# A change to a kernel

A Trainium2 kernel in raw Bass. Each change is traced through the code before it is run; then its result is given, and at the end why.

## The inputs

From the reference program:

~~~python
kernel_name = 'mk_gnn_preln_d4_gnn_r64_111ab1'
~~~

The reference program's inputs, by name, type and shape:

~~~text
x: float32 [100000, 64]
src: int32 [50000]
dst: int32 [50000]
edge_type_16: int32 [50000]
L0_gnn_weight: float32 [16, 64, 64]
L1_gnn_Wl: float32 [3, 64, 64]
L1_gnn_Wr: float32 [3, 64, 64]
L1_gnn_b: float32 [3, 64]
L2_gnn_weight1: float32 [64, 64]
L2_gnn_weight2: float32 [64, 64]
L3_gnn_Wl1: float32 [128, 64]
L3_gnn_bl1: float32 [128]
L3_gnn_Wr1: float32 [128, 64]
L3_gnn_br1: float32 [128]
L3_gnn_att1: float32 [4, 32]
L3_gnn_bias1: float32 [128]
L3_gnn_Wl2: float32 [64, 128]
L3_gnn_bl2: float32 [64]
L3_gnn_Wr2: float32 [64, 128]
L3_gnn_br2: float32 [64]
L3_gnn_att2: float32 [1, 64]
L3_gnn_bias2: float32 [64]
~~~

## The kernel

This version passes the check below. Parts that the changes do not touch are left out, as marked.

~~~python
from contextlib import ExitStack
import numpy as np
import concourse.bass as bass
from concourse import mybir
ALU = mybir.AluOpType
ACT = mybir.ActivationFunctionType
F32 = mybir.dt.float32
F16 = mybir.dt.float16
BF16 = mybir.dt.bfloat16
I32 = mybir.dt.int32
AX_X = mybir.AxisListType.X
P = 128
N = 100000
E = 50000
D = 64
D2 = 2 * D
C = 28
CHUNKS = 14
TURNS = CHUNKS // 2
TILES = C * CHUNKS
ROWS = P * TILES
G4 = 4
GROUPS = C // G4
PC = 14
PCHUNKS = TILES // PC
NP_ = 125
NT = N // NP_
NC = 16
# ... lines 29 to 33 left out
HI = (N >> 8) + 1
# ... lines 35 to 58 left out
def build_program(nc, x, src, dst, etype, w0, wl, wr, wb, w1, w2, gwl1, gbl1, gwr1, gbr1, gatt1, gbias1,
                  gwl2, gbl2, gwr2, gbr2, gatt2, gbias2, out):
    with ExitStack() as ctx:
# ... lines 62 to 65 left out
        def rows(name, width=D):
            return dram(name, [P, TILES * width])
        def by_row(t, width=D):
# ... lines 69 to 87 left out
        first_seg, last_seg, first_tail = edges("first_seg"), edges("last_seg"), edges("first_tail")
        inv_in, rs_in, rs_src, rs_dst = edges("inv_in"), edges("rs_in"), edges("rs_src"), edges("rs_dst")
        etf = edges("etf")
        tmp = edges("tmp")
        srci, dsti = edges("srci", I32), edges("dsti", I32)
        srcq, dstq = edges("srcq", I32), edges("dstq", I32)
        EE = sb("EE", [P, 3 * HEADS, TILES])
# ... lines 95 to 97 left out
        HH = sb("HH", [P, 2, C * D2])
        R = sb("R", [P, 2, C * D2])
        O = sb("O", [P, 2, C * D2])
        PG = sb("PG", [P, 2, PC * D])
        AT = sb("AT", [P, 2, 512])
        SX = sb("SX", [P, 2, 1024])
        XC = sb("XC", [P, C * D])
        SQ = sb("SQ", [P, C * D])
# ... lines 106 to 110 left out
        iota_h = sb("iota_h", [P, HI + 1], F16)
        relc = sb("relc", [P, RELS // 2])
        ones = sb("ones", [3, P], BF16)
        zeroh = sb("zeroh", [P, 512], F16)
# ... lines 115 to 132 left out
        CARRY = sb("CARRY", [P, P])
# ... lines 134 to 138 left out
        PS = ctx.enter_context(nc.psum_tensor("PS", [P, 8, 512], F32))
# ... lines 140 to 149 left out
        s_xn = [sem(f"node_rows_loaded{j}") for j in range(7)]
        s_nvars, s_ndevs, s_nscales = sem("node_variances"), sem("node_deviations"), sem("node_scales")
        s_nh, s_nunit, s_nput, s_nadd = sem("node_h_halves"), sem("node_units_made"), sem("node_units_put"), sem("node_rows_added")
        s_nout = [sem(f"node_rows_stored{j}") for j in range(3)]
        s_rscaled = sem("second_operands_scaled")
        s_hot2, s_counted, s_deg = sem("source_one_hots_made"), sem("sources_counted"), sem("out_degree_step")
# ... lines 156 to 181 left out
        s_turned, s_copied = sem("groups_transposed"), sem("transposed_copied")
        s_mult, s_out = sem("groups_multiplied"), sem("products_copied")
        s_ready, s_done = sem("chunk_ready"), sem("chunk_done")
        s_carry = sem("carry_multiplied")
# ... lines 186 to 213 left out
        CD = C * D
        ALL = GROUPS * CHUNKS
        def edge_units(v):
            made = [("step0", v), ("back2", v - 3)], [("step1", v - 1), ("sum", v - 1), ("back1", v - 2)], [("step2", v - 2), ("back0", v - 1)]
# ... lines 218 to 220 left out
        EDGE_RING = 3
# ... lines 222 to 230 left out
        ident16, types16 = zeroh[:, 512 - P:], tmp[:].bitcast(F16)[:, 0:TILES]
# ... lines 232 to 235 left out
        for i in range(CHUNKS + 2):
            NORMS += [("table0", i - 2)] * (0 <= i - 2 < CHUNKS) + [("h", i + 1)] * (i + 1 < CHUNKS) + [("lone3", i - 1)] * (0 <= i - 1 < CHUNKS)
        NORM_AT = {norm: n for n, norm in enumerate(NORMS)}
# ... lines 239 to 245 stand in the diff
        spare = EE[:].rearrange("p k t -> p (k t)")
        homes = [t[:, NW:NW + NW4] for t in upper] + [spare[:, 4 * NW:4 * NW + NW4], flat[2][:, 400:400 + NW4], flat[2][:, 900:900 + NW4],
                                                      W0[:].rearrange("p j f -> p (j f)")[:, 0:NW4]]
# ... lines 249 to 261 stand in the diff
                         [flat[2][:, k * 512:k * 512 + NW4] for k in range(2)]],
                        [[flat[1][0:NP_, 5 * NW + (5 * b + k) * NC:5 * NW + (5 * b + k + 1) * NC] for k in range(5)] for b in range(2)])
        NSTATS = tmp[0:NP_, 0:6 * NC].rearrange("p (c k) -> p c k", k=6)
# ... lines 265 to 270 stand in the diff
        def early_units(t):
            return node_units(t - 2, 0, EARLY_GROUPS)
        RSTATS = flat[2][:, 0:6 * C].rearrange("p (c k) -> p c k", k=6)
        RLN = [flat[2][:, (6 + k) * C:(7 + k) * C] for k in range(6)]
        RNORMS = len(NORMS)
        by_feature = lambda t: t.rearrange("p (f t) -> p f t", t=C)
# ... lines 277 to 286 stand in the diff
        def slots_at(at):
            return range(-(-at * NSLOTS // (4 * CHUNKS)), -(-(at + 1) * NSLOTS // (4 * CHUNKS)))
        FEATS_AT_ONCE = 8
        INFO_LEFT = TILES - 56
        SP_KEEPS = range(2, 22)
        def kept_rows(turn):
            by_sp = turn in SP_KEEPS
            return (s_pst_sp if by_sp else s_pst)[turn % 2], 16 * sum((at in SP_KEEPS) == by_sp for at in range(turn % 2, turn + 1, 2))
        HOT_COLS = 7
        HOT_BATCHES = TILES // HOT_COLS // 4
        HOT_P = [SX[:].bitcast(F16)[:, b, 0:HOT_COLS * P].rearrange("p (j n) -> p j n", n=P) for b in range(2)]
        HOT_T = [XB[:].bitcast(F16)[:, b, 0:HOT_COLS * TILES].rearrange("p (j n) -> p j n", n=TILES) for b in range(2)]
        HOT_AT = [flat[3][:, b * 2 * HOT_COLS:(b + 1) * 2 * HOT_COLS].rearrange("p (f j) -> p f j", f=2) for b in range(2)]
        SRC_P, SRC_T = EE[:, 8, :], EE[:, 9, :]
        MASKED = [SX[:].rearrange("p b n -> p (b n)"), EE[:, 6:, :].rearrange("p k t -> p (k t)")[:, 0:2048]]
        LAST_PARTS = ((0, 3 * G4), (3 * G4, 2 * G4), (5 * G4, 2 * G4))
# ... lines 303 to 308 stand in the diff
                before[phase, name] = counts.get(name, 0)
                counts[name] = counts.get(name, 0) + n
        plan("prep", patch=16, carry=1, ln=1)
        LAYERS = [f"layer{k}" for k in range(4)]
        for k, layer in enumerate(LAYERS):
            normed = k >= 2
            plan(layer, ld=TURNS * 16, res=normed * TURNS * 16, st=(1 + normed) * TURNS * 16, tot=TURNS * 16, gath=TURNS * 16 * G4,
                 scan=CHUNKS, ready=GROUPS * CHUNKS + 1, group=GROUPS * CHUNKS + 1, done=(CHUNKS + len(LAST_PARTS)) * normed, ln=normed, carry=1,
# ... lines 317 to 328 left out
        SUM_LAG = 2
# ... lines 330 to 333 left out
        XL = [t.rearrange("p b n -> p (b n)") for t in (G[:], XB[:])]
# ... lines 335 to 337 left out
        def chunk(t, c, width):
            return t[:, bass.ds(c * width, width)]
        def over(ap, n):
            return ap.unsqueeze(2).broadcast_to([ap.shape[0], ap.shape[1], n])
        def cut(ap, n=D):
            return ap.rearrange("p (m n) -> p m n", n=n)
        def paired(eng, turns, body, start=0):
            with eng.Fori(start, turns) as it:
                for b in range(2):
                    body(2 * it + b, it, b)
# ... lines 348 to 358 left out
        def _(sp):
# ... lines 360 to 364 left out
            for to, of, loaded in ((dsti, dst, s_dst), (srci, src, s_in), (tmp[:].bitcast(I32), etype, s_in)):
                for first, end in ((0, EVEN), (EVEN, FULL)):
                    sp.dma_start(to[first:end, :], of[first * TILES:end * TILES].rearrange("(p t) -> p t", t=TILES)).then_inc(loaded, 16)
                sp.dma_start(to[FULL:P, 0:REST], of[FULL * TILES:E].rearrange("(p t) -> p t", p=1)).then_inc(loaded, 16)
# ... lines 369 to 386 left out
            def load_x(i):
# ... lines 388 to 390 left out
                sp.dma_start(XS[k], chunk(xsrc, i, CD)).then_inc(s_x[k], 16)
            def load_xd(i):
                for b in range(2):
                    sp.wait_ge(*kept_rows(PCHUNKS + 2 * i + b))
                sp.dma_start(XD, chunk(xdst, i, CD)).then_inc(s_xd, 16)
            def keep(name, to, i, of):
                sp.dma_start(chunk(to, i, CD), of).then_inc(s_kept[name][i % 2], 16)
# ... lines 398 to 401 left out
            for i in range(CHUNKS + 2):
# ... lines 403 to 424 left out
                if 0 <= chained < CHUNKS:
                    sp.wait_ge(s_added, chained + 1)
                    sp.dma_start(chunk(resid[0], chained, CD), XD).then_inc(s_kept_res, 16)
            for name in s_kept:
                for b in range(2):
                    sp.wait_ge(s_kept[name][b], 16 * TURNS)
# ... lines 431 to 433 left out
            sp.dma_start(states_l2[ROWS:ROWS + 1, :], XC[0:1, 0:D]).then_inc(s_lone, 16)
# ... lines 435 to 437 left out
            def products_out(phase):
                def wait(i, b):
                    sp.wait_ge(s_out, before[phase, "group"] + AHEAD + GROUPS * (i + 1))
# ... lines 441 to 443 left out
                    sp.wait_ge(s_done, before[phase, "done"] + 1 + i)
                return wait
            def patched(phase, n):
# ... lines 447 to 453 stand in the diff
            def early_nodes(t):
# ... lines 455 to 462 stand in the diff
                def right_in(i, b):
                    sp.dma_start(cut(HH[:, b, :], D2)[:, :, D:], cut(chunk(table[k], i, CD))).then_inc(s_ld[b], 16)
                def residual_in(i, b):
                    sp.dma_start(XB[:, b, :], chunk(resid[k - 2], i, CD)).then_inc(s_res[b], 16)
                def states_out(i, b):
                    sp.dma_start(chunk(table[k + 1], i, CD), O[:, b, 0:CD]).then_inc(s_st[b], 16)
                    if normed:
                        sp.dma_start(chunk(resid[k - 1], i, CD), XB[:, b, :]).then_inc(s_st[b], 16)
                def stored(b, turns):
                    sp.wait_ge(s_st[b], before[layer, "st"] + 16 * kept * turns)
                def body(i, b, last_it, first=False, more=True):
                    sp.wait_ge(s_scan, before[layer, "scan"] + 1 + i)
                    sp.dma_start(chunk(total[k + 1], i, CD), R[:, b, 0:CD]).then_inc(s_tot[b], 16)
                    if normed and not first:
                        sp.wait_ge(s_done, before[layer, "done"] + i)
                        states_out(i - 1, 1 - b)
                    if more:
                        sp.wait_ge(s_copied, before[layer, "group"] + GROUPS * (i + 1))
                        right_in(i + 2, b)
                    if not normed:
                        sp.wait_ge(s_out, before[layer, "group"] + AHEAD + GROUPS * (i + 1))
                        states_out(i, b)
                    elif not first and not (isinstance(i, int) and i == CHUNKS - 1):
                        stored(1 - b, last_it + 1)
                        residual_in(i + 1, 1 - b)
                for b in range(2):
# ... lines 489 to 513 stand in the diff
                    sp.wait_ge(s_tot[b], before[layer, "tot"] + 16 * (TURNS + 1))
                    stored(b, TURNS)
                if k == 3:
                    for j in range(3):
                        sp.wait_ge(s_nout[j], 16 * len(range(j, EARLY, 3)))
# ... lines 519 to 522 left out
            def att1_states(i, b):
                sp.dma_start(XB[:, b, :], chunk(table[4], i * (-1) + (CHUNKS - 1), CD)).then_inc(s_ld[b], 16)
            def att1_turn(i, it, b, more=True):
# ... lines 526 to 529 left out
                sp.dma_start(chunk(xl1, i * (-1) + (CHUNKS - 1), 2 * CD), O[:, b, :]).then_inc(s_st[b], 16)
# ... lines 531 to 533 left out
            for b in range(2):
                att1_turn(CHUNKS - 2 + b, None, b, more=False)
                sp.wait_ge(s_st[b], before["att1", "st"] + 16 * TURNS)
            barrier()
            def load_sums(i, b):
                sp.dma_start(XL[b], chunk(xl1, i, 2 * CD)).then_inc(s_ld[b], 16)
# ... lines 540 to 542 left out
            def sums(i, it, b, more=True):
# ... lines 544 to 546 left out
                sp.dma_start(chunk(total_g1, i, 2 * CD), R[:, b, :]).then_inc(s_st[b], 16)
                products_out("sum1")(i, b)
                sp.dma_start(chunk(table_l2, i, CD), O[:, b, 0:CD]).then_inc(s_rows[b], 16)
                sp.dma_start(chunk(table_r2, i, CD), O[:, b, CD:]).then_inc(s_rows[b], 16)
            paired(sp, TURNS - 1, sums)
            for b in range(2):
                sums(CHUNKS - 2 + b, TURNS - 1, b, more=False)
                sp.wait_ge(s_rows[b], 32 * (TURNS + 1))
                sp.wait_ge(s_st[b], before["sum1", "st"] + 16 * TURNS)
# ... lines 556 to 563 left out
            def dst_rows(i, b):
                sp.dma_start(XB[:, b, :], chunk(table_r2, CHUNKS - 1 - i, CD)).then_inc(s_ld[b], 16)
# ... lines 566 to 569 left out
            for i in range(CHUNKS):
# ... lines 571 to 574 left out
                sp.dma_start(chunk(xl2, CHUNKS - 1 - i, CD), NEAR[i % 4]).then_inc(s_kept_near[i % 4], 16)
# ... lines 576 to 603 left out
        def _(pool):
# ... lines 605 to 675 left out
            def keep_rows(turn):
                b, to = turn % 2, (xsrc, xdst)[turn // PCHUNKS]
# ... lines 678 to 719 left out
            for k, layer in enumerate(LAYERS):
                normed = k >= 2
# ... lines 722 to 775 left out
        def _(dve):
# ... lines 777 to 779 left out
            def col(k):
                return cols[:, k:k + 1]
# ... lines 782 to 991 left out
            def by_parts(out_, in0, in1, op, size=G4):
                n = out_.shape[1]
                for at in range(0, n, size):
                    some = slice(at, min(at + size, n))
                    last = tt(out_[:, some], in0[:, some], in1[:, some], op)
                return last
# ... lines 998 to 1042 left out
            def beside(i, g):
                now, chained, summed = i + 1, i - 1, i - 2
                if g == 0 and 0 <= summed < CHUNKS:
                    dve.wait_ge(s_added, summed + 1)
                    stats("table0", summed, XD)
                if g == 1:
                    if 0 <= summed < CHUNKS:
                        scale("table0", summed)
                    if now < CHUNKS:
                        dve.wait_ge(s_x[now % 3], 16 * (now // 3 + 1))
                        stats("h", now, XS[now % 3])
                if g == 2 and now < CHUNKS:
                    scale("h", now)
                if not 0 <= chained < CHUNKS:
                    return
                if 2 <= g <= 4:
                    sum_messages(chained, (range(0, 24), range(24, 48), range(48, D))[g - 2])
                if g == 4:
                    add_chain(chained)
                if g == 5:
                    dve.wait_ge(s_chain, chained + 1)
                    stats("lone3", chained, O[:, chained % 2, 0:CD])
                if g == 6:
                    scale("lone3", chained)
                    add_x_of_dst(chained)
# ... lines 1068 to 1165 left out
            def new_states(k, layer, part, i, b, first, n):
                some, rows_ = slice(first, first + n), slice(first * D, (first + n) * D)
# ... lines 1168 to 1170 left out
                dve.wait_ge(s_out, before[layer, "group"] + AHEAD + GROUPS * i + (first + n) // G4)
# ... lines 1172 to 1185 left out
                dve.scalar_tensor_tensor(out=shift, in0=total_, scalar=-0.5, in1=inv, op0=ALU.mult, op1=ALU.mult).then_inc(s_scales, 1)
            def new_first(layer):
                o, xb = FIRST_OUT, FIRST_RESID
# ... lines 1189 to 1196 stand in the diff
                    last = dve.bn_stats(NSTATS[:, j, :], rows_[:, j * D:(j + 1) * D])
                step(last)
                tt(total_n, NSTATS[:, :, 1], NSTATS[:, :, 4], ALU.add)
                tt(spread_n, NSTATS[:, :, 2], NSTATS[:, :, 5], ALU.add)
                step(tt(NDIFF, NSTATS[:, :, 1], NSTATS[:, :, 4], ALU.subtract))
                step(dve.scalar_tensor_tensor(out=NDIFF, in0=NDIFF, scalar=D / 4.0, in1=NDIFF, op0=ALU.mult, op1=ALU.mult))
                tt(spread_n, spread_n, NDIFF, ALU.add).then_inc(s_nvars, 1)
            def node_scale(k):
                total_n, _, dev_n, inv_n, shift_n = nodes(k).norms[k % 2]
                dve.wait_ge(s_ndevs, k + 1)
                if k >= 2:
                    dve.wait_ge(s_nh, 2 * k - 2)
                step(dve.reciprocal(inv_n, dev_n))
                dve.scalar_tensor_tensor(out=shift_n, in0=total_n, scalar=-0.5, in1=inv_n, op0=ALU.mult, op1=ALU.mult).then_inc(s_nscales, 1)
# ... lines 1211 to 1217 stand in the diff
                if g == 2 and t % 2 == 1 and t // 2 < EARLY:
                    node_scale(t // 2)
                if g == 4 and t % 2 == 0 and 0 <= t // 2 - 4 < EARLY:
                    node_add(t // 2 - 4)
            for b in range(2):
                dve.sem_inc(s_tot[b], 16)
            for k, layer in enumerate(LAYERS):
                normed = k >= 2
                def rows_of(i, it, b, between=None):
# ... lines 1227 to 1229 left out
                    for g in range(GROUPS):
# ... lines 1231 to 1246 left out
                            else:
                                dve.wait_ge(s_ld[b], before[layer, "ld"] + 16 * (it + 1))
                            step(dve.memset(col(SCR), 0.0))
# ... lines 1250 to 1257 stand in the diff
                def source_hots(i):
                    for h in range(2):
                        step(cast(HOT_AT[h], EE[:, 8:10, bass.ds(i * (2 * HOT_COLS) + (k * 2 * HOT_BATCHES + h) * HOT_COLS, HOT_COLS)]))
                        dve.wait_ge(s_counted, i * 2 + (k * 2 * HOT_BATCHES + h + 1))
                        for j in range(HOT_COLS):
                            ts(HOT_P[h][:, j, :], iota_h[:, 0:P], HOT_AT[h][:, 0, j:j + 1], None, ALU.is_equal)
                            last = ts(HOT_T[h][:, j, :], iota_h[:, 0:TILES], HOT_AT[h][:, 1, j:j + 1], None, ALU.is_equal)
                        last.then_inc(s_hot2, 1)
                if k == 2:
                    dve.wait_ge(s_counted, 4 * HOT_BATCHES + AHEAD + 1)
                    ts(SRC_P, PS[:, 0, 0:TILES], 1.0, None, ALU.max).then_inc(s_deg, 1)
# ... lines 1269 to 1280 stand in the diff
                    def turn(i, it, b, last_it):
                        rows_of(i, it, b, lambda: finish(i - 1, last_it, 1 - b))
                    for i in range(1, CHUNKS):
                        turn(i, i // 2, i % 2, (i - 1) // 2)
                    step.reset()
                    patch()
                    dve.wait_ge(s_res[1], before[layer, "res"] + 16 * TURNS)
                    dve.wait_ge(s_done, before[layer, "done"] + CHUNKS - 1)
                    for part, (first, n) in enumerate(LAST_PARTS):
                        new_states(k, layer, CHUNKS - 1 + part, CHUNKS - 1, 1, first, n)
                else:
                    def turn(i, it, b):
# ... lines 1293 to 1299 stand in the diff
                if normed:
                    dve.wait_ge(s_out, before[layer, "group"] + AHEAD + GROUPS * CHUNKS + 1)
                    new_first(layer)
# ... lines 1303 to 1393 left out
            def weights(i, k):
# ... lines 1395 to 1397 left out
                if k == 0:
                    made = ts(z, z, 1e-16, None, ALU.add)
                elif k == 1:
                    made = dve.reciprocal(z, z)
                else:
                    made = tt(some, some, z, ALU.mult)
                made.then_inc(s_rscaled, 1)
            def weigh(n, half):
                i, g = divmod(n, GROUPS)
                b, first = i % 2, g * G4 + half * (G4 // 2)
# ... lines 1408 to 1410 left out
                rows_ = head_rows(XL[b][:, first * D2:(first + G4 // 2) * D2])
# ... lines 1412 to 1435 left out
            for n in range(ALL + SUM_LAG):
                i, g = divmod(n, GROUPS)
                for q in range(G4):
# ... lines 1439 to 1444 left out
                    if q >= 2 and n >= SUM_LAG:
                        made = elu(n - SUM_LAG, slice((q - 2) * 256, (q - 1) * 256))
# ... lines 1447 to 1509 left out
            def weighted2(i, it, b, first=False):
# ... lines 1511 to 1516 left out
                for g in range(GROUPS):
                    rows_, at = slice(g * G4 * D, (g + 1) * G4 * D), bass.ds(i * C + g * G4, G4)
# ... lines 1519 to 1536 left out
        def _(pe):
# ... lines 1538 to 1603 left out
            def edge_unit(stage, u):
                n = UNIT_AT[stage, u]
                bank, k = 5 + n % EDGE_RING, u % 2
# ... lines 1607 to 1643 left out
            pe.matmul(PS[:, 5, 0:D], CARRY[:], LAST[1], start=True, stop=True).then_inc(s_ecarry, 1)
# ... lines 1645 to 1647 left out
            pe.matmul(PS[:, 3, D:3 * D], cols[:, MISS:MISS + 1].broadcast_to([P, P]), WG2[:], start=True, stop=True).then_inc(s_carry, 1)
            barrier()
            def turn(phase, i, b, g, n=G4, freed=None):
                if phase in LAYERS or phase == "sum1":
                    pe.wait_ge(s_ready, before[phase, "ready"] + GROUPS * i + g + 1)
                else:
                    pe.wait_ge(s_ready, before[phase, "ready"] + 1 + i)
                if phase == "att1":
                    pe.wait_ge(s_left, GROUPS * i + g + 1)
                if 2 <= g < GROUPS:
                    pe.wait_ge(*(freed(i, g - 2) if freed else (s_copied, before[phase, "group"] + GROUPS * i + g - 1)))
                k = (g + b * GROUPS) % 2
                for q in range(n):
                    last = pe.transpose(PS[:, 4 + k, q * P:(q + 1) * P], HH[:, b, (g * G4 + q) * D2:(g * G4 + q + 1) * D2], ident[:])
                last.then_inc(s_turned, 1)
            def multiply(phase, i, b, g, weights, bias, width, n=G4, to_bank=None, ready=None):
                k = (g + b * GROUPS) % 2
                at = before[phase, "group"] + GROUPS * i + g
                if ready is None:
                    pe.wait_ge(s_copied, before[phase, "group"] + GROUPS * i + g + 1)
# ... lines 1668 to 1679 left out
            def products(phase, *how, beside=None):
                def body(i, it, b):
                    for g in range(GROUPS + 2):
                        if g < GROUPS:
                            turn(phase, i, b, g)
                        if g >= 2:
                            multiply(phase, i, b, g - 2, *how)
# ... lines 1687 to 1706 stand in the diff
                    for q in range(4):
                        last = pe.transpose(PS[0:NP_, bank, q * P:(q + 1) * P], home.lone[2][k][:, q * NP_:(q + 1) * NP_], ident[:])
                else:
                    which = int(stage[4])
                    pe.wait_ge(s_nput, NODE_AT["turn" if which == 0 else f"step{which - 1}", w] + 1)
                    last = pe.matmul(PS[:, bank, 0:4 * NP_], WS[:, which, :], home.turned[k] if which == 0 else home.lone[which - 1][k],
                                     start=True, stop=True, skip_group_check=True)
                last.then_inc(s_nunit, 1)
# ... lines 1715 to 1728 stand in the diff
                        pe.wait_ge(s_hot2, i * 2 + (k * 2 * HOT_BATCHES + h + 1))
                        for j in range(HOT_COLS):
                            last = pe.matmul(PS[:, 0, 0:TILES], HOT_P[h][:, j, :], HOT_T[h][:, j, :], start=False, stop=False, skip_group_check=True)
                        last.then_inc(s_counted, 1)
# ... lines 1733 to 1745 stand in the diff
                multiply(layer, CHUNKS, 0, 0, *how, n=1)
                barrier()
            def sums1(i, b, g):
                k = (g + b * GROUPS) % 2
                at = before["att1", "group"] + GROUPS * i + g
                pe.wait_ge(s_copied, at + 1)
                pe.wait_ge(s_out, at + 1)
                pe.matmul(PS[:, k, :], WG1[:, 0:D2], AT[:, k, :], start=True, stop=True, skip_group_check=True)
                for q in range(G4):
                    last = pe.matmul(PS[:, 6 + k, q * P:(q + 1) * P], AT[:, k, q * P:(q + 1) * P], WG1[:, D2:], start=True, stop=True,
                                     skip_group_check=True)
                last.then_inc(s_mult, 1)
            def scored1(i, b, g):
                k = (g + b * GROUPS) % 2
                pe.wait_ge(s_leaky, GROUPS * i + g + 1)
                for q in range(G4):
                    at = (g * G4 + q) * HEADS
                    last = pe.matmul(PS[:, 2 + b, at:at + HEADS], SX[:, k, q * P:(q + 1) * P], ATTD[:], start=True, stop=True,
                                     skip_group_check=True)
# ... lines 1765 to 1775 left out
            def softmax(heads, at, spread=False):
# ... lines 1777 to 1787 left out
                pe.matmul(PS[:, 2, 0:heads], CARRY[:], tz[:, 4, 0:heads], start=True, stop=True).then_inc(s_sm, 1)
# ... lines 1789 to 1799 left out
            def multiply1(n, width=G4):
                k = n % 2
                pe.wait_ge(s_elu, n + 1 + AHEAD)
                pe.wait_ge(s_out, before["sum1", "group"] + n + 1)
                for q in range(width):
                    pe.matmul(PS[:, 6 + k, q * D2:(q + 1) * D2], ELU[n % 4][:, q * P:(q + 1) * P], WG2[:], start=q == 0, stop=False,
                              skip_group_check=True)
                pe.matmul(cut(PS[:, 6 + k, 0:width * D2], D2)[:, :, D:], ones[:], PARTS[:, 3].unsqueeze(1).broadcast_to([3, width, D]), start=False,
                          stop=True, skip_group_check=True).then_inc(s_mult, 1)
# ... lines 1809 to 1816 left out
            pe.matmul(PS[:, 3, 0:D2], CARRY[:], R[:, 1, (C - 1) * D2:], start=True, stop=True).then_inc(s_carry, 1)
# ... lines 1818 to 1821 left out
            for v in range(NROUNDS):
                for unit in node_units(v):
                    node_unit(*unit)
            barrier()
# ... lines 1826 to 1832 stand in the diff
            barrier = Barrier(act)
            act.wait_ge(s_fill, 6)
            loads = [(W0[r * D:(r + 1) * D], w0.rearrange("(j r) k o -> r k j o", r=2)[r]) for r in range(2)]
# ... lines 1836 to 1838 left out
            loads += [(SQ[:, 0:D], gwl1), (SQ[:, D:D2], gwr1), (SQ[0:D, D2:2 * D2], gwl2), (SQ[D:P, D2:2 * D2], gwr2)]
# ... lines 1840 to 1848 left out
            for to, of in loads:
                act.dma_start(to, of).then_inc(s_w, 16)
# ... lines 1851 to 1855 left out
            with act.Fori(0, HTURNS) as it:
                for b in range(2):
# ... lines 1858 to 1867 left out
                    act.activation(one_, one_, ACT.Relu, bias=onec[:], scale=-1.0).then_inc(s_hot_low, 1)
            barrier()
            def square(n, ln, parts=P):
                act.wait_ge(s_xc, ln)
                act.activation(SQ[0:parts, 0:n * D], XC[0:parts, 0:n * D], ACT.Square).then_inc(s_sq, 1)
# ... lines 1873 to 1879 left out
            def turned(u):
# ... lines 1881 to 1884 left out
                act.copy(AT[:, u % 2, :], PS[:, u % 2, :]).then_inc(s_at, 1)
            def message_out(u):
                act.wait_ge(s_mhalf, 2 * u + 2)
                if u >= 2:
                    act.wait_ge(s_unit, UNIT_AT["sum", u - 2] + 1)
                act.copy(MSG[u % 2], PS[:, 4, 0:256]).then_inc(s_mcopy, 1)
            def put(stage, u):
# ... lines 1892 to 1899 left out
                to = {"sum": R[:, b, 0:CD], "back0": HH[:, b, 0:CD], "back1": HH[:, b, CD:], "back2": O[:, b, 0:CD]}[stage]
# ... lines 1901 to 1919 left out
            def beside(i, g):
                now, chained, summed = i + 1, i - 1, i - 2
                if g == 0 and 0 <= summed < CHUNKS:
                    normal("lone3", summed, 1, O[:, summed % 2, 0:CD], O[:, summed % 2, 0:CD], s_lnorm3)
                if g in (1, 2) and 0 <= summed < CHUNKS:
                    normal("table0", summed, g - 1, XD, R[:, summed % 2, CD:], s_norm0)
                if g in (3, 4) and now < CHUNKS:
                    h_half(now, g - 3)
                if g == 6 and 0 <= chained < CHUNKS:
                    normal("lone3", chained, 0, O[:, chained % 2, 0:CD], O[:, chained % 2, 0:CD], s_lnorm3)
# ... lines 1930 to 1959 left out
            def copy(phase, i, b, g, n=G4):
# ... lines 1961 to 1964 left out
                act.copy(AT[:, k, 0:n * P], PS[:, 4 + k, 0:n * P]).then_inc(s_copied, 1)
            def multiplied(phase, i, g):
                act.wait_ge(s_mult, before[phase, "group"] + GROUPS * i + g + 1 + AHEAD)
            def out_rows(func, free=None):
                def put(phase, i, b, g, n=G4, free=free):
# ... lines 1970 to 1975 left out
            def products(phase, first, put, beside=None):
                def body(i, it, b):
                    for g in range(GROUPS + 2):
                        if g < GROUPS:
                            first(phase, i, b, g)
                        if g >= 2:
                            put(phase, i, b, g - 2)
                        if beside:
                            beside(i, g)
                return body
            def node_put(stage, w):
                n, k = NODE_AT[stage, w], w % 2
                bank, half, home = node_bank(n), (w % 2) * NW // 2, nodes(w // 2)
# ... lines 1989 to 2000 left out
            def node_root(k):
                act.wait_ge(s_nvars, k + 1)
                act.activation(nodes(k).norms[k % 2][2], nodes(k).norms[k % 2][1], ACT.Sqrt, bias=epsc[0:NP_, :], scale=1.0 / D).then_inc(s_ndevs, 1)
            def node_half(k, half, parts=range(2)):
                act.wait_ge(s_nscales, k + 1)
# ... lines 2006 to 2012 stand in the diff
            def early_nodes(t, g):
                units = early_units(t)
                if g < len(units):
                    node_put(*units[g])
                if g == 4 and t % 2 == 0 and t // 2 < EARLY:
                    node_root(t // 2)
                if g in (5, 6) and 1 <= t <= EARLY_GROUPS:
                    node_half((t - 1) // 2, (t - 1) % 2, [g - 5])
            for k, layer in enumerate(LAYERS):
                normed = k >= 2
                def free(i, b):
                    act.wait_ge(s_st[b], before[layer, "st"] + ((i - b) * (8 * (1 + normed)) if not isinstance(i, int) else
# ... lines 2025 to 2036 left out
                def deviations(count, first, n):
                    act.wait_ge(s_vars, normed_at + count)
                    act.activation(RLN[2][:, first:first + n], RLN[1][:, first:first + n], ACT.Sqrt, bias=epsc[:], scale=1.0 / D).then_inc(s_devs, 1)
# ... lines 2040 to 2053 left out
                def first_row():
                    copy(layer, CHUNKS, 0, 0, 1)
                    multiplied(layer, CHUNKS, 0)
                    act.activation(FIRST_OUT, PS[:, 6, 0:D], ACT.Relu if k < 2 else ACT.Identity).then_inc(s_out, 1)
                def normed_last():
                    for part, (first, n) in enumerate(LAST_PARTS):
                        deviations(CHUNKS + part, first, n)
                        act.wait_ge(s_scales, normed_at + CHUNKS + part)
                        normal_rows(1, first, n).then_inc(s_done, 1)
                put = out_rows(ACT.Relu if k < 2 else ACT.Identity, free)
                if k == 2:
                    act.wait_ge(s_deg, 1)
                    act.activation(rs_dst[:], SRC_P, ACT.Sqrt).then_inc(s_deg, 1)
                if k == 3:
                    scaled(0, range(GROUPS))
                    for i in range(CHUNKS):
                        def beside(i, g):
                            if i + 1 < CHUNKS and g < GROUPS:
# ... lines 2072 to 2078 stand in the diff
                elif k == 2:
                    for i in range(CHUNKS):
# ... lines 2081 to 2092 stand in the diff
                barrier()
            def score_sums(phase, i, b, g):
                k = (g + b * GROUPS) % 2
                multiplied(phase, i, g)
                if isinstance(g, int) and g >= 2:
                    act.wait_ge(s_scored, GROUPS * i + g - 1)
                act.activation(SX[:, k, 0:512], PS[:, k, :], ACT.Identity, bias=blc[:, 0:1]).then_inc(s_sums, 1)
            def scores1(i, it, b):
                def left(g):
                    act.wait_ge(s_g[b][g], before["att1", "gath"] + 16 * G4 * (it + 1))
                    some = slice(g * G4, (g + 1) * G4)
                    act.copy(cut(HH[:, b, :], D2)[:, some, 0:D], cut(G[:, b, :])[:, some]).then_inc(s_left, 1)
                def first(phase, i, b, g):
# ... lines 2106 to 2117 left out
            def exponential(n, width=G4):
                some, turned_ = slice(0, width * P), PS[:, TURNED_IN[n % 4], 0:width * P]
                act.wait_ge(s_turned, before["sum1", "group"] + n + 1)
                if n >= 4:
                    act.wait_ge(s_mult, before["sum1", "group"] + AHEAD + n - 3)
                act.activation(ELU[n % 4][:, some], turned_, ACT.Relu, bias=bias1c[:])
                act.wait_ge(s_elu, n + 1)
                act.activation(SX[:, n % 2, some], turned_, ACT.Exp, bias=bias1c[:]).then_inc(s_exp, 1)
            def second_operands(n, width=G4):
# ... lines 2127 to 2130 left out
                act.wait_ge(s_mult, before["sum1", "group"] + n + 1 + AHEAD)
                act.copy(O[:, b, :].rearrange("p (s m f) -> p s m f", s=2, f=D)[:, :, g * G4:g * G4 + width],
                         PS[:, 6 + n % 2, 0:width * D2].rearrange("p (m s f) -> p s m f", s=2, f=D)).then_inc(s_out, 1)
# ... lines 2134 to 2144 left out
            def rest_flags(i):
                act.wait_ge(s_rest, i + 1)
                if i >= 2:
                    act.wait_ge(s_scan2, i - 1)
                at = (CHUNKS - 1 - i) * C
                act.copy(REST[i % 2][:, :, 0:C - 1], rest[:, at:at + C - 1].unsqueeze(1).broadcast_to([P, D, C - 1])).then_inc(s_rest, 1)
            for i in range(2):
                rest_flags(i)
            for k in range(2):
                node_root(EARLY + k)
# ... lines 2155 to 2163 stand in the diff
                if k + 1 < NCHUNKS:
                    node_half(k + 1, v % 2)
                if v % 2 == 1 and k + 3 < NCHUNKS:
# ... lines 2167 to 2188 left out
~~~

## The check

Each version is built for the chip and then run in the instruction-level simulator with its race detector on. The run must end, and the outputs must be finite and agree with the reference within bounds. A version can fail by a data race, a semaphore race, a deadlock, NaN or inf, wrong values, a read of memory that it has not written, or a refusal by the build. The simulator fills memory that was never written with NaN and refuses most reads of bytes that still belong to an earlier tile.

## Change 1, to the kernel above

~~~diff
--- before.py
+++ after.py
@@ -239,7 +239,8 @@
         KIND = {"h": 0, "table0": 1, "lone3": 2}
         flat = [t.rearrange("p b n -> p (b n)") for t in (R[:], O[:], PG[:], fw[:].rearrange("p b f k -> p b (f k)"))]
         NW = NC * D
-        EARLY = 10
+        EARLY = 18
+        RING = 6
         EARLY_GROUPS = 2 * EARLY
         NW4 = 4 * NP_
         upper = [R[:, 0, CD:], R[:, 1, CD:], O[:, 0, CD:], O[:, 1, CD:]]
@@ -249,13 +250,13 @@
         class Nodes:
             def __init__(self, rows_in, halves_, rows_out, turned_, lone_, norms_):
                 self.x, self.h, self.r, self.turned, self.lone, self.norms = rows_in, halves_, rows_out, turned_, lone_, norms_
-        IN_LAYERS = Nodes([t[0:NP_, 0:NW] for t in upper] + [spare[0:NP_, j * NW:(j + 1) * NW] for j in range(3)],
-                          [SX[0:NP_, j, :] for j in range(2)],
-                          [XC[0:NP_, D:D + NW], SQ[0:NP_, D:D + NW], spare[0:NP_, 3 * NW:4 * NW]],
+        IN_LAYERS = Nodes([t[0:NP_, 0:NW] for t in upper] + [spare[0:NP_, j * NW:(j + 1) * NW] for j in range(2)],
+                          [[SX[0:NP_, j, 448:960] for j in range(2)], [t[0:NP_, D + NW:D + NW + 512] for t in (XC, SQ)]],
+                          [XC[0:NP_, D:D + NW], SQ[0:NP_, D:D + NW], spare[0:NP_, 2 * NW:3 * NW]],
                           homes[0:2], [homes[2:4], homes[4:6], homes[6:8]],
                           [[tmp[0:NP_, (7 + 5 * b + k) * NC:(8 + 5 * b + k) * NC] for k in range(5)] for b in range(2)])
         IN_ATT2 = Nodes([flat[0][0:NP_, j * NW:(j + 1) * NW] for j in range(7)],
-                        [flat[1][0:NP_, j * NW:(j + 1) * NW] for j in range(2)],
+                        [[flat[1][0:NP_, (2 * j + h) * NW // 2:(2 * j + h + 1) * NW // 2] for h in range(2)] for j in range(2)],
                         [flat[1][0:NP_, (2 + j) * NW:(3 + j) * NW] for j in range(3)],
                         [AT[:, k, 0:NW4] for k in range(2)],
                         [[SX[:, k, 0:NW4] for k in range(2)], [SX[:, k, 512:512 + NW4] for k in range(2)],
@@ -265,6 +266,13 @@
         NDIFF = tmp[0:NP_, 6 * NC:7 * NC]
         def nodes(k):
             return IN_LAYERS if k < EARLY else IN_ATT2
+        def node_slot_of(k):
+            return k % RING if k < EARLY else (k - EARLY) % 7
+        def node_rows(k):
+            return nodes(k).x[node_slot_of(k)]
+        def node_loads(k):
+            at = node_slot_of(k)
+            return s_xn[at], 16 * sum(node_slot_of(j) == at for j in range(k + 1))
         def node_units(v, first=EARLY_GROUPS, end=NGROUPS):
             made = [("turn", v), ("step0", v - 1), ("step1", v - 2), ("step2", v - 3), ("back", v - 4)]
             return [(stage, first + w) for stage, w in made if 0 <= w < end - first]
@@ -277,10 +285,10 @@
         REST = [by_feature(SQ[:]), by_feature(flat[1][:, 5 * NW + 10 * NC:5 * NW + 10 * NC + CD])]
         NEAR = [G[:, 0, :], G[:, 1, :], HH[:, 0, CD:], HH[:, 1, CD:]]
         NROUNDS = NGROUPS - EARLY_GROUPS + 4
-        EARLY_UNITS = [unit for t in range(2 * CHUNKS) for unit in early_units(t)]
+        EARLY_UNITS = [unit for t in range(4 * CHUNKS) for unit in early_units(t)]
         NODE_UNITS = EARLY_UNITS + [unit for v in range(NROUNDS) for unit in node_units(v)]
         NODE_AT = {unit: n for n, unit in enumerate(NODE_UNITS)}
-        BANKS, EARLY_BANKS = 8, (1, 2, 0)
+        BANKS, EARLY_BANKS = 8, (1, 2, 3)
         def node_bank(n):
             return EARLY_BANKS[n % 3] if n < len(EARLY_UNITS) else (n - len(EARLY_UNITS)) % BANKS
         NSLOTS = NCHUNKS - EARLY + NLAG
@@ -303,6 +311,7 @@
         NORMS_OF_LAYER = CHUNKS - 1 + len(LAST_PARTS)
         FIRST_OUT = flat[2][:, 12 * C:12 * C + D]
         FIRST_RESID = VB[:]
+        CARRIED = PS[:, 7, 256:256 + D]
         counts, before = {}, {}
         def plan(phase, **adds):
             for name, n in adds.items():
@@ -447,7 +456,7 @@
                 sp.wait_ge(s_patched, before[phase, "patched"] + 16 * n)
             x_nodes, out_nodes = (t.rearrange("(p t) f -> p (t f)", p=NP_) for t in (x, out))
             def load_nodes(c):
-                sp.dma_start(nodes(c).x[c % 7], chunk(x_nodes, c, NW)).then_inc(s_xn[c % 7], 16)
+                sp.dma_start(node_rows(c), chunk(x_nodes, c, NW)).then_inc(node_loads(c)[0], 16)
             def store_nodes(c):
                 sp.wait_ge(s_nadd, c + 1)
                 sp.dma_start(chunk(out_nodes, c, NW), nodes(c).r[c % 3]).then_inc(s_nout[c % 3], 16)
@@ -455,8 +464,8 @@
                 c = (t - 9) // 2
                 if t % 2 == 1 and 0 <= c < EARLY:
                     store_nodes(c)
-                    if c + 7 < EARLY:
-                        load_nodes(c + 7)
+                    if c + RING < EARLY:
+                        load_nodes(c + RING)
             def layer_program(k, layer):
                 normed = k >= 2
                 kept = 1 + normed
@@ -489,25 +498,20 @@
                     right_in(b, b)
                     if normed:
                         residual_in(b, b)
-                if k == 2:
-                    for c in range(7):
+                if k == 0:
+                    for c in range(RING):
                         load_nodes(c)
                 body(0, 0, None, first=True)
-                if normed:
-                    for i in range(1, CHUNKS - 3):
-                        early_nodes(CHUNKS * (k - 2) + i - 1)
-                        body(i, i % 2, (i - 1) // 2)
-                    early_nodes(CHUNKS * (k - 2) + CHUNKS - 4)
-                else:
-                    with sp.Fori(0, TURNS - 2) as it:
-                        body(2 * it + 1, 1, it)
-                        body(2 * it + 2, 0, it)
+                for i in range(1, CHUNKS - 3):
+                    early_nodes(CHUNKS * k + i - 1)
+                    body(i, i % 2, (i - 1) // 2)
+                early_nodes(CHUNKS * k + CHUNKS - 4)
                 body(CHUNKS - 3, 1, TURNS - 2)
                 body(CHUNKS - 2, 0, TURNS - 2, more=False)
                 body(CHUNKS - 1, 1, TURNS - 1, more=False)
+                for i in range(CHUNKS - 3, CHUNKS):
+                    early_nodes(CHUNKS * k + i)
                 if normed:
-                    for i in range(CHUNKS - 3, CHUNKS):
-                        early_nodes(CHUNKS * (k - 2) + i)
                     sp.wait_ge(s_done, before[layer, "done"] + NORMS_OF_LAYER)
                     states_out(CHUNKS - 1, 1)
                 for b in range(2):
@@ -1189,8 +1193,8 @@
                 step(tt(xb, xb, o, ALU.add))
                 norm(xb, o, 1, before[layer, "ln"] + 1).then_inc(s_done, 1)
             def node_stats(k):
-                rows_, (total_n, spread_n) = nodes(k).x[k % 7], nodes(k).norms[k % 2][0:2]
-                dve.wait_ge(s_xn[k % 7], 16 * (k // 7 + 1))
+                rows_, (total_n, spread_n) = node_rows(k), nodes(k).norms[k % 2][0:2]
+                dve.wait_ge(*node_loads(k))
                 if k >= 2:
                     dve.wait_ge(s_nscales, k - 1)
                 for j in range(NC):
@@ -1211,7 +1215,7 @@
             def node_add(k):
                 rows_ = nodes(k).r[k % 3]
                 dve.wait_ge(s_nput, NODE_AT["back", 2 * k + 1] + 1)
-                by_parts(cut(rows_), cut(rows_), cut(nodes(k).x[k % 7]), ALU.add).then_inc(s_nadd, 1)
+                by_parts(cut(rows_), cut(rows_), cut(node_rows(k)), ALU.add).then_inc(s_nadd, 1)
             def early_nodes(t, g):
                 if g == 2 and t % 2 == 0 and t // 2 < EARLY:
                     node_stats(t // 2)
@@ -1250,8 +1254,7 @@
                         operands(k, i, b, g).then_inc(s_ready, 1)
                         if g == 1 and between:
                             between()
-                        if normed:
-                            early_nodes(CHUNKS * (k - 2) + i, g)
+                        early_nodes(CHUNKS * k + i, g)
                 def finish(i, it, b):
                     dve.wait_ge(s_res[b], before[layer, "res"] + 16 * (it + 1))
                     new_states(k, layer, i, i, b, 0, C)
@@ -1269,12 +1272,13 @@
                     dve.wait_ge(s_deg, 2)
                     step.reset()
                     step(dve.reciprocal(rs_dst[:], rs_dst[:]))
-                    step(tt(tmp[:], rs_dst[:], first_tail[:], ALU.mult))
-                    step(dve.tensor_reduce(col(RSDST_FT), tmp[:], AX_X, ALU.add))
+                    at_first = SX[:, 0, 0:TILES]
+                    step(tt(at_first, rs_dst[:], first_tail[:], ALU.mult))
+                    step(dve.tensor_reduce(col(RSDST_FT), at_first, AX_X, ALU.add))
                 def patch():
                     dve.wait_ge(s_patch, before[layer, "patch"] + 16 * (2 + normed))
                     dve.wait_ge(s_carry, before[layer, "carry"] + 1)
-                    step(tt(R[:, 0, 0:D], R[:, 0, 0:D], PS[:, 3, 0:D], ALU.add))
+                    step(tt(R[:, 0, 0:D], R[:, 0, 0:D], CARRIED, ALU.add))
                     first_operands(k).then_inc(s_ready, 1)
                 if normed:
                     rows_of(0, 0, 0)
@@ -1293,7 +1297,8 @@
                         step.reset()
                         source_hots(i)
                         rows_of(i, it, b)
-                    paired(dve, TURNS, turn)
+                    for i in range(CHUNKS):
+                        turn(i, i // 2, i % 2)
                 if not normed:
                     step.reset()
                     patch()
@@ -1687,20 +1692,18 @@
                         if beside:
                             beside(i, g)
                 return body
-            def carry(phase, width, at):
-                pe.matmul(PS[:, 3, 0:width], CARRY[:], R[:, 1, at - width:at], start=True, stop=True).then_inc(s_carry, 1)
+            def carry(phase, width, at, to):
+                pe.matmul(to, CARRY[:], R[:, 1, at - width:at], start=True, stop=True, skip_group_check=True).then_inc(s_carry, 1)
             def node_unit(stage, w):
                 n, k = NODE_AT[stage, w], w % 2
                 bank, half, home = node_bank(n), (w % 2) * NW // 2, nodes(w // 2)
                 ring, first = (3, 0) if n < len(EARLY_UNITS) else (BANKS, len(EARLY_UNITS))
                 if n >= first + ring:
                     pe.wait_ge(s_nput, n + 1 - ring)
-                elif first == 0 and bank == 0:
-                    pe.wait_ge(s_deg, 1)
                 if stage == "turn":
                     pe.wait_ge(s_nh, w + 1)
                     for q in range(4):
-                        last = pe.transpose(PS[:, bank, q * NP_:(q + 1) * NP_], home.h[w // 2 % 2][:, half + q * P:half + (q + 1) * P],
+                        last = pe.transpose(PS[:, bank, q * NP_:(q + 1) * NP_], home.h[w // 2 % 2][w % 2][:, q * P:(q + 1) * P],
                                             ident[0:NP_, 0:NP_])
                 elif stage == "back":
                     pe.wait_ge(s_nput, NODE_AT["step2", w] + 1)
@@ -1715,14 +1718,13 @@
             for k, layer in enumerate(LAYERS):
                 how = (WD[:, k, :], PARTS[:, k], D) if k < 3 else (W12[:], None, D)
                 def early_nodes(i, g):
-                    units = early_units(CHUNKS * (k - 2) + i)
+                    units = early_units(CHUNKS * k + i)
                     if g < len(units):
                         node_unit(*units[g])
                 def beside(i, g):
-                    if k >= 2:
-                        early_nodes(i, g)
-                    if isinstance(i, int) and i == CHUNKS - 1 and g == GROUPS - 1:
-                        carry(layer, D, C * D)
+                    early_nodes(i, g)
+                    if i == CHUNKS - 1 and g == GROUPS - 1:
+                        carry(layer, D, C * D, CARRIED)
                 made = products(layer, *how, beside=beside)
                 def counted(i, it, b):
                     for h in range(2):
@@ -1733,13 +1735,8 @@
                     made(i, it, b)
                 if k == 0:
                     pe.matmul(PS[:, 0, 0:TILES], zeroh[:, 0:P], iota_h[:, 0:TILES], start=True, stop=False, skip_group_check=True).then_inc(s_counted, AHEAD)
-                if k < 2:
-                    paired(pe, TURNS - 1, counted)
-                    for i in range(CHUNKS - 2, CHUNKS):
-                        counted(i, i // 2, i % 2)
-                else:
-                    for i in range(CHUNKS):
-                        made(i, i // 2, i % 2)
+                for i in range(CHUNKS):
+                    (counted if k < 2 else made)(i, i // 2, i % 2)
                 if k == 1:
                     pe.matmul(PS[:, 0, 0:TILES], zeroh[:, 0:P], iota_h[:, 0:TILES], start=False, stop=True, skip_group_check=True).then_inc(s_counted, 1)
                 turn(layer, CHUNKS, 0, 0, 1)
@@ -1826,7 +1823,7 @@
             softmax(1, SM_SECOND)
             barrier()
             barrier()
-            carry("sum2", D, C * D)
+            carry("sum2", D, C * D, PS[:, 3, 0:D])
             barrier()
         @block.scalar
         def _(act):
@@ -2006,7 +2003,8 @@
                 if k >= 2:
                     act.wait_ge(s_nunit, NODE_AT["turn", 2 * k - 3] + 1)
                 for j in range(half * NC // 2 + parts[0] * NC // 4, half * NC // 2 + (parts[-1] + 1) * NC // 4):
-                    last = act.activation(nodes(k).h[k % 2][:, j * D:(j + 1) * D], nodes(k).x[k % 7][:, j * D:(j + 1) * D], ACT.Relu,
+                    at = j - half * NC // 2
+                    last = act.activation(nodes(k).h[k % 2][half][:, at * D:(at + 1) * D], node_rows(k)[:, j * D:(j + 1) * D], ACT.Relu,
                                           bias=nodes(k).norms[k % 2][4][:, j:j + 1], scale=nodes(k).norms[k % 2][3][:, j:j + 1])
                 if parts[-1] == 1:
                     last.then_inc(s_nh, 1)
@@ -2072,7 +2070,7 @@
                                 scaled(i + 1, [g])
                             if i:
                                 normed_before(i, (i - 1) % 2, g)
-                            early_nodes(CHUNKS + i, g)
+                            early_nodes(CHUNKS * 3 + i, g)
                         products(layer, copy, put, beside)(i, i // 2, i % 2)
                     first_row()
                     normed_last()
@@ -2081,12 +2079,15 @@
                         def beside(i, g):
                             if i:
                                 normed_before(i, (i - 1) % 2, g)
-                            early_nodes(i, g)
+                            early_nodes(CHUNKS * 2 + i, g)
                         products(layer, copy, put, beside)(i, i // 2, i % 2)
                     first_row()
                     normed_last()
                 else:
-                    paired(act, TURNS, products(layer, copy, put))
+                    for i in range(CHUNKS):
+                        def beside(i, g):
+                            early_nodes(CHUNKS * k + i, g)
+                        products(layer, copy, put, beside)(i, i // 2, i % 2)
                     first_row()
                 if normed:
                     norm(1, before[layer, "ln"] + 1)
@@ -2155,9 +2156,11 @@
             for half in range(2):
                 node_half(EARLY, half)
             node_root(EARLY + 2)
+            flagged = 2
             for v in range(NROUNDS):
-                if v % 6 == 5 and (v + 7) // 6 < CHUNKS:
-                    rest_flags((v + 7) // 6)
+                while flagged < CHUNKS and slots_at(4 * flagged + 1).start <= v // 2 + 5:
+                    rest_flags(flagged)
+                    flagged += 1
                 for unit in node_units(v):
                     node_put(*unit)
                 k = EARLY + v // 2
~~~

### Trace

1. The diff, hunk by hunk.
- EARLY goes from 10 to 18, and RING = 6 is new.
- IN_LAYERS: x has 6 slots, h is split into four 512-column halves (SX 448:960, XC and SQ 1088:1600), and the third output slot moves to spare 2048:3072.
- IN_ATT2: h gets the same half indexing.
- Helpers node_slot_of, node_rows and node_loads are new, and node_loads uses s_xn.
- EARLY_UNITS covers 56 turns, and EARLY_BANKS becomes (1, 2, 3).
- CARRIED = PS[:, 7, 256:320] is new.
- SP: loads start in layer 0, early_nodes runs in every layer, and the Fori is unrolled.
- DVE: stats, add and early_nodes use the helpers, at_first sits in SX 0:392, patch reads CARRIED, and the loop is unrolled.
- PE: carry takes a destination and skip_group_check, the s_deg wait goes, and the loops are unrolled.
- ACT: node_half indexing, early_nodes in all layers, and the rest_flags schedule.

2. Do the new homes overlap layer 0 and 1 data? HOT_P is 7*128 = 896 fp16 per slot, or 448 fp32, so SX 0:448. The half starts at 448 and ends at 960, under 1024. XC and SQ hold 28*64 = 1792 columns. Output rows use 64:1088 and the half uses 1088:1600. SRC_P begins at 8*392 = 3136 in EE and SRC_T ends at 3920. x uses 0:2048, the output slot 2048:3072 and the home 4096:4596. The old slot 3072:4096 would have hit SRC_P, and moving it avoids that. Disjoint.

3. Does tmp survive? Node norms use columns 112:272 of tmp and the stats use 0:112. The whole-tile write of tmp at k == 2 would destroy live norms, but it now goes to SX[:, 0, 0:392]. DVE waits there for s_counted at 4*HOT_BATCHES+AHEAD+1, the closing count matmul, so HOT_P has been read. Closed by that wait.

4. x ring of 6. Slot 0 takes c = 0, 6, 12. SP runs store_nodes(0) at t = 9, after s_nadd >= 1, which node_add(0) gives at t = 8, g = 4. load_nodes(6) follows, and node_stats(6) is at t = 12 with s_xn[0] >= 32. For the last refill, c = 11 at t = 31 loads 17, and its stats are at t = 34. At chunk EARLY = 18 the slot is 0, and node_loads counts chunks 0, 6, 12 and 18, giving 64. Every reader uses the same helper. The count agrees.

5. Can SP's late turns deadlock the output ring? At layer 0, t = 11 and t = 13 are handled after body(13). They store c = 1 and c = 2. The slot of c = 1 is wanted again by c = 4, whose first back is w = 8 at t = 14, in the next layer. Layer 1 stores c = 8 at t = 25, and c = 11 first writes back at t = 28. Layer 2 stores 15 and 16, and c = 18 belongs to IN_ATT2. No cycle appears.

6. Schedule range. early_units(t) is node_units(t-2, 0, 36), so the last back is w = 35 at t = 41. The last add is c = 17 at t = 42 and the last store at t = 43. All are under 56. ACT roots and halves use the same t. Layer 3's wait covers len(range(j, 18, 3)) = 6 stores per slot. Good.

7. Counting bank. Bank 0 accumulates in layers 0 and 1 without start. With node banks 1, 2 and 3, no node unit's start clears its bits. The removed wait on s_deg guarded only bank 0, so its removal is sound. The prep result in PS[:, 3, D:3*D] is multiplied before a barrier. Its reader is left out, so nothing is claimed about it.

8. rest_flags. The new loop calls rest_flags(2) when slots_at(9).start <= v//2+5. NLAG and the DVE slot loop are left out. At f = 13 the slot is at least ceil(53*32/56) = 31, and v reaches 67 so that v//2+5 = 38. A modest NLAG still issues every flag. No printed line shows a cycle.

9. The carry. Does anything else use bank 7 then? Products go to PS[:, 6+k] with k = (g + b*GROUPS) % 2. Width D and four tiles take columns 0:256, so bytes 256:320 are separate. Chunk 13 has b = 1, so g = 4 gives (4+7)%2 = 1, bank 7. PE's trip g = 6 runs turn(6), multiply(4) into bank 7, then beside(13, 6). early_nodes has at most five units, so none falls on g = 6. Next comes carry(layer, D, C * D, CARRIED), whose only line is the matmul with then_inc(s_carry, 1).

10. What orders that write against ACT? ACT waits s_mult for group 4 and then reads bank 7's product rows to make O. The matmul that raises s_mult is directly in front of carry on PE, and carry has no wait on s_out. PE may therefore write bank 7, columns 256:320, while ACT reads columns 0:256 of bank 7 on the same partitions. Disjoint columns do not help: the Trainium skill's PSUM page says a TensorE write and a ScalarE read in one bank and quadrant collide even on disjoint columns, and should be guarded by bank. In the earlier code carry wrote bank 3, which neither the products nor the early node units used.

11. Does the start flag spoil a sum? multiply(4) is finished in PE order and multiply(6) opens a new group, so clearing the bits loses no partial sum. CARRIED itself is not overwritten by columns 0:256. The numbers stay right if no collision occurs.

12. The reader. patch() waits for s_patch and s_carry, then DVE reads CARRIED. Group 6 of chunk 13 has (6+7)%2 = 1, bank 7 again, and PE multiplies it at trip g = 8, after carry. DVE is not made to wait for that multiply or for ACT's s_out on it. A second unordered pair lies in the same bank, with timing set by the patch DMA.

13. Remaining: unrolled i is a Python int, bass.ds accepts it, and `isinstance(i, int)` branches exist. carry("sum2") keeps PS[:, 3, 0:D] between barriers. Both close.

14. The ring, the homes and the counts hold. The fault is bank 7: carry follows multiply(4) with nothing ordering it against ACT's read of that bank, in layer 0 first and on every schedule as an ordering gap. The DVE read is a second one. Bytes do not overlap, so a detector that looks only at bytes would let it through, which leaves real doubt. The forecast is a PSUM bank conflict.

Verdict before the run: it fails with a data race (chance of passing: 42 in 100).

### Result

The version failed with a data race.

~~~text
PsumBankConflict: PSUM bank conflict (core 0): Activation READ(PS) and the earlier PE WRITE(PS) both use PSUM bank 7, partitions 0-31, and nothing orders them: the earlier instruction is PE instruction #7479 and engine Activation is only synchronized with PE instructions through #7478.
Prior Instruction I-38468 :  PE Matmult out=[dt.float32@PS_set+3840:[[4096, 128], [1, 64]]] in=[dt.float32@R_set+5312:[[7168, 128], [1, 64]], dt.float32@CARRY_set:[[128, 128], [1, 128]]] start_tensor_calc=True stop_tensor_calc=True tile_size=(128, 128) tile_position=(0, 0)  update:S[carry_multiplied]++1
Current Instruction I-50218 : ACT Activation wait:S[groups_multiplied]>=98 out=[dt.float32@O_set+4608:[[7168, 128], [1, 256]]] in=[dt.float32@PS_set+3584:[[4096, 128], [1, 256]], 0, 1, 0] func=ActivationFunctionType.Relu  update:S[products_copied]++1
~~~

## Trying a fix

Step 10 found this: PE #7479 is `carry` into bank 7, and Activation's wait of 98 reaches only #7478, `multiply` of group 4. Step 12's pair is the same slip. `carry` must follow every product of the layer and wait until ACT has copied them.

~~~diff
--- before.py
+++ after.py
@@ -1724,5 +1724,6 @@
                 def beside(i, g):
                     early_nodes(i, g)
-                    if i == CHUNKS - 1 and g == GROUPS - 1:
+                    if i == CHUNKS - 1 and g == GROUPS + 1:
+                        pe.wait_ge(s_out, before[layer, "group"] + AHEAD + GROUPS * CHUNKS)
                         carry(layer, D, C * D, CARRIED)
                 made = products(layer, *how, beside=beside)
~~~

At trip g = 8 group 6 has been multiplied, and the wait covers ACT's last read of bank 7. The first row uses bank 6, so DVE reads `CARRIED` alone before the barrier. ACT's 98 copies do not need `patch`, whose `s_ready` comes later, so no cycle appears. The remaining risk is a second fault in the moved homes, the left-out reader of bank 3, or the `rest_flags` schedule, which this run never reached. Chance of passing: 69 in 100.

The patched version passed the check.

The pass confirms that the reported conflict is gone and that the semaphore waits close without a deadlock; the patched version was not run on a chip. The patch cures the fault and keeps the longer early schedule. It gives up the overlap of `carry` with the layer's last product groups. The try says that `carry` must follow every product of the layer, which is too strong: only the products in bank 7 share its bank, and the first row's product, in bank 6, still comes after `carry`. The try's mention of a reader of bank 3 rests on left-out lines, and the `rest_flags` hunk was tested only together with the rest.

## Why change 1 failed

Two engines in one PSUM bank and quadrant need ordering, even on disjoint columns: the Trainium skill's PSUM page gives this rule, and the checker's message names the bank and the partitions, 0-31. Before the change `carry` wrote bank 3, apart from the products and the early node units. A chip could be harmed: the page reports `PSUM_COLLISION` and wrong reads (this kernel on a chip: not run).

The trace in hindsight. The forecast was right, and for the reported cause. Step 10 decided it, and steps 9 and 14 placed it.

The result settles step 14's doubt: the checker works by bank, not only by bytes. Step 12's second pair, DVE reading `CARRIED` while PE multiplies group 6 into bank 7, was never reported, and whether it was unordered, as step 12 says, rests on the left-out lines that raise `s_patch`. The patched version does not have it: `carry` follows that multiply and ACT's copy of it, and the first row's product uses bank 6.

Step 9 writes "bytes 256:320" where it means columns of four bytes each; the regions are disjoint all the same. Step 8 guessed a modest NLAG. Step 7 left the reader of the prep result in bank 3 open.

To carry over. When a small PSUM result moves into free columns of a bank that another engine drains, check every access to that bank and quadrant for ordering. The semaphore of the preceding matmul does not cover the one issued right after it.
